# A change to a kernel

A Trainium2 kernel in raw Bass. Each change is traced through the code before it is run; then its result is given, and at the end why.

## The inputs

From the reference program:

~~~python
kernel_name = 'mk_rec_standalone_d1_rec_r8_ec5f32'
_drawn_inputs = setup_inputs
def setup_inputs(seed: int=0):
    np.random.seed(seed)
    _w = jnp.asarray
    def _rec_inputs():
        import jax
        import jax.numpy as jnp
        _rk = jax.random.key(seed)
        r_x0 = jax.random.bernoulli(jax.random.fold_in(_rk, 1), 1e-05, (1024, 12500)).astype(jnp.float32)
        r_x1 = jax.random.bernoulli(jax.random.fold_in(_rk, 2), 2e-05, (1024, 6250)).astype(jnp.float32)
        r_x2 = jax.random.bernoulli(jax.random.fold_in(_rk, 3), 5e-05, (1024, 2500)).astype(jnp.float32)
        r_x3 = jax.random.bernoulli(jax.random.fold_in(_rk, 4), 0.0001, (1024, 1250)).astype(jnp.float32)
        r_x4 = jax.random.bernoulli(jax.random.fold_in(_rk, 5), 0.0002, (1024, 625)).astype(jnp.float32)
        r_x5 = jax.random.bernoulli(jax.random.fold_in(_rk, 6), 0.0005, (1024, 250)).astype(jnp.float32)
        r_x6 = jax.random.bernoulli(jax.random.fold_in(_rk, 7), 0.001, (1024, 1000)).astype(jnp.float32)
        r_x7 = jax.random.bernoulli(jax.random.fold_in(_rk, 8), 0.002, (1024, 500)).astype(jnp.float32)
        r_x8 = jax.random.bernoulli(jax.random.fold_in(_rk, 9), 0.005, (1024, 200)).astype(jnp.float32)
        r_x9 = jax.random.bernoulli(jax.random.fold_in(_rk, 10), 0.01, (1024, 100)).astype(jnp.float32)
        return (r_x0, r_x1, r_x2, r_x3, r_x4, r_x5, r_x6, r_x7, r_x8, r_x9)
    r_x0, r_x1, r_x2, r_x3, r_x4, r_x5, r_x6, r_x7, r_x8, r_x9 = _rec_inputs()
    def _L0_rec_setup():
        import jax, jax.numpy as jnp
        import numpy as np
        VOCABS = [12500, 6250, 2500, 1250, 625, 250, 1000, 500, 200, 100]
        BATCH = 1024
        EMB_DIM = 64
        key = jax.random.key(seed)
        inp = {}
        for i, v in enumerate(VOCABS):
            key, k_idx, k_w = jax.random.split(key, 3)
            idx = jax.random.randint(k_idx, (BATCH,), 0, v)
            inp[f'x{i}'] = jax.nn.one_hot(idx, v, dtype=jnp.float32)
            inp[f'w{i}'] = jax.random.normal(k_w, (v, EMB_DIM), dtype=jnp.float32) * 0.05
        return inp
    _L0_rec_all = _L0_rec_setup()
    _L0_rec_in = {k: v for k, v in _L0_rec_all.items() if k in ('w0', 'w1', 'w2', 'w3', 'w4', 'w5', 'w6', 'w7', 'w8', 'w9')}
    del _L0_rec_all
    return {'r_x0': r_x0, 'r_x1': r_x1, 'r_x2': r_x2, 'r_x3': r_x3, 'r_x4': r_x4, 'r_x5': r_x5, 'r_x6': r_x6, 'r_x7': r_x7, 'r_x8': r_x8, 'r_x9': r_x9, 'L0_rec_w0': _L0_rec_in['w0'], 'L0_rec_w1': _L0_rec_in['w1'], 'L0_rec_w2': _L0_rec_in['w2'], 'L0_rec_w3': _L0_rec_in['w3'], 'L0_rec_w4': _L0_rec_in['w4'], 'L0_rec_w5': _L0_rec_in['w5'], 'L0_rec_w6': _L0_rec_in['w6'], 'L0_rec_w7': _L0_rec_in['w7'], 'L0_rec_w8': _L0_rec_in['w8'], 'L0_rec_w9': _L0_rec_in['w9']}
def setup_inputs(seed=0):
    import zlib
    import numpy as np
    out = dict(_drawn_inputs(seed))
    spreads = {}
    factors = {}
    for name, (base, spread) in spreads.items():
        noise = np.random.default_rng([zlib.crc32(name.encode()), seed]).standard_normal(out[name].shape)
        drawn = base * np.exp(spread * noise) if base else spread * noise
        out[name] = jnp.asarray(drawn.astype(out[name].dtype))
    for name, factor in factors.items():
        out[name] = (out[name] * factor).astype(out[name].dtype)
    return out
~~~

## The kernel

This version passes the check below. Lines that stand in the diff are not repeated here, as marked.

~~~python
# ... lines 1 to 3 stand in the diff
ALU = mybir.AluOpType
ACT = mybir.ActivationFunctionType
F32 = mybir.dt.float32
F32R = mybir.dt.float32r
U32 = mybir.dt.uint32
U8 = mybir.dt.uint8
BF16 = mybir.dt.bfloat16
I32 = mybir.dt.int32
P = 128
D = 64
BATCH = 1024
NB = BATCH // P
HALF = BATCH // 2
VOCABS = [12500, 6250, 2500, 1250, 625, 250, 1000, 500, 200, 100]
NT = len(VOCABS)
ROWS_OF = [-(-v // P) for v in VOCABS]
TILES = [tiles + 1 for tiles in ROWS_OF]
TAIL = [0] * NT
H = "halves"
FULL = [2, 2, 2, 2]
ORDER = [
    (8, [[1, 1]]),
    (9, [[1]]),
    (5, [[1, 1]]),
    (4, [[2, 1, 2]]),
    (7, [[2, 2]]),
    (3, [[2, 2], [2, 1, 2, 1]]),
# ... lines 31 to 37 stand in the diff
GROUP = sum(FULL)
LOAD = 4
RING = 20
LANDS = 16
SETS = 5
WHOLES = 3
PAIRS = 4
AHEAD = 3
COPY_AFTER, TURN_AFTER, TAKE_AFTER = 1, 2, 4
PROBE = 1.0 + 2.0 ** -20
class Chunk:
    def __init__(self, k, table, tile, n, at, half=None):
        self.k, self.table, self.tile, self.n, self.at = k, table, tile, n, at
        self.halves = (0, 1) if half is None else (half,)
        self.first, self.width = (half or 0) * HALF, len(self.halves) * HALF
        self.group = self.count = None
class Load:
    def __init__(self, i, table, tile, n, first, width, at):
        self.i, self.table, self.tile, self.n, self.at = i, table, tile, n, at
        self.first, self.width, self.length = first, width, n * width
        self.land, self.turn = i % LANDS, i // LANDS
class Count:
    def __init__(self, c, loads, chunks):
        self.c, self.loads, self.chunks = c, loads, chunks
        self.at, self.length = loads[0].at, sum(load.length for load in loads)
        for chunk in chunks:
            chunk.count = self
class Group:
    def __init__(self, g, place, table, tile, sizes, k):
        self.g, self.place, self.table, self.tile = g, place, table, tile
        self.whole, self.pair = g % WHOLES, g % PAIRS
        self.chunks, at = [], 0
# ... lines 70 to 77 stand in the diff
        for chunk in self.chunks:
            chunk.group = self
        self.tiles, self.end = at, k + len(self.chunks)
def plan():
    groups, k = [], 0
    for n, (table, lists) in enumerate(ORDER):
        tile = 0
        for sizes in lists:
            groups.append(Group(len(groups), n, table, tile, sizes, k))
            k, tile = groups[-1].end, tile + groups[-1].tiles
        assert tile == ROWS_OF[table] and (lists[-1][-1] == H) == (table == LAST)
    return groups
GROUPS = plan()
CHUNKS = [chunk for group in GROUPS for chunk in group.chunks]
NGROUPS, NCHUNKS = len(GROUPS), len(CHUNKS)
def plan_counts():
    lists = []
    for group in GROUPS:
# ... lines 96 to 103 stand in the diff
        lists.append(joined)
# ... lines 105 to 124 stand in the diff
            chunk.place, place = place, place + chunk.n * chunk.width
            chunk.load = max((load for load in own if load.at < place), key=lambda load: load.at)
# ... lines 127 to 140 stand in the diff
FLAG_MAX = P * sum(ROWS_OF) * BATCH
def due(k, after):
    return [n for n in range(NT - 1) if min(END[n] - 1 + after, NCHUNKS - 1) == k]
def rec_kernel(nc, xs, ws, out):
    x_dram = [x.rearrange("(p t) b -> p (t b)", p=P) for x in xs]
    w_dram = [w.rearrange("(p t) d -> p (t d)", p=P) for w in ws]
    with ExitStack() as ctx:
        def sb(name, shape, dt):
            return ctx.enter_context(nc.sbuf_tensor(name, shape, dt))
        def sem(name):
            return ctx.enter_context(nc.semaphore(name))
        sums = ctx.enter_context(nc.psum_tensor("sums", [P, NB, 512], F32))
        x_ring = sb("x_ring", [P, RING * BATCH], F32)
# ... lines 154 to 165 stand in the diff
        identity = sb("identity", [P, P], F32)
        probe = sb("probe", [P, 1], F32)
        probe_high = sb("probe_high", [P, 1], F32R)
        whole = [sb(f"whole{i}", [P, 2, GROUP, D], F32) for i in range(WHOLES)]
        high = [sb(f"high{i}", [P, GROUP, 2 * D], F32R) for i in range(PAIRS)]
        low = [sb(f"low{i}", [P, GROUP, 2 * D], F32R) for i in range(PAIRS)]
        turned = [sb(f"turned{i}", [P, BATCH], F32) for i in range(2)]
        total = sb("total", [P, BATCH], F32)
        weight = sb("weight", [P, 1], F32)
        results = sb("results", [P, NT + 1, NB, D], F32)
        w_landed = [sem(f"w_landed{i}") for i in range(WHOLES)]
        x_landed = [sem(f"x_landed{s}") for s in range(LANDS)]
        x_multiplied = sem("x_multiplied")
        ones_counted = sem("ones_counted")
        set_counted = sem("set_counted")
        squared = sem("squared")
        high_ready = sem("high_ready")
        probe_ready = sem("probe_ready")
        parts_ready = sem("parts_ready")
        constants = sem("constants")
        unit_ready = sem("unit_ready")
        sums_copied = sem("sums_copied")
        sums_turned = sem("sums_turned")
        emb_copied = sem("emb_copied")
        added = sem("added")
        total_turned = sem("total_turned")
# ... lines 192 to 200 stand in the diff
        flag_ready = sem("flag_ready")
        stored = sem("stored")
        gx_landed = sem("gx_landed")
        gw_landed = sem("gw_landed")
        gx_ready = sem("gx_ready")
        g_multiplied = sem("g_multiplied")
        g_added = sem("g_added")
        g_chain = sem("g_chain")
        g_done = sem("g_done")
# ... lines 210 to 217 stand in the diff
            return 2 * (n % 2) + half
# ... lines 219 to 228 stand in the diff
        g_weights = in_ring(4 * BATCH, 2 * D).rearrange("p (m d) -> p m d", m=2)
        @block.sync
        def _(sp):
            free = 0
            for load in LOADS:
                if load.free > free:
                    free = load.free
                    sp.wait_ge(ones_counted, free)
                    sp.wait_ge(set_counted, COUNTS[free - 1].chunks[-1].k + 1)
                at = load.tile * BATCH + load.first
                sp.dma_start(in_ring(load.at, load.length), x_dram[load.table][:, at:at + load.length]
                             ).then_inc(x_landed[load.land], 16)
            for n, (t, _) in enumerate(ORDER[:-1]):
                sp.wait_ge(emb_copied, n + 1)
                sp.dma_start(out[t + 1], results[:, t + 1, :, :]).then_inc(stored, 16)
# ... lines 244 to 253 stand in the diff
                        sp.wait_ge(g_multiplied, base + i + 1)
                        sp.dma_start(in_ring(0, BATCH), x_dram[t][:, bass.ds(i * BATCH, BATCH)]
                                     ).then_inc(gx_landed, 16)
                        sp.dma_start(g_weights[:, 0, :], w_dram[t][:, bass.ds(i * D, D)]
                                     ).then_inc(gw_landed, 16)
                    base += ROWS_OF[t]
                sp.wait_ge(g_done, 1)
# ... lines 261 to 266 stand in the diff
                if group.g >= WHOLES:
                    act.wait_ge(parts_ready, group.g - WHOLES + 1)
                at = group.tile * D
                act.dma_start(whole[group.whole][:, 0, 0:group.tiles, :],
                              w_dram[group.table][:, at:at + group.tiles * D]
                              ).then_inc(w_landed[group.whole], 16)
            def square(group):
                act.wait_ge(w_landed[group.whole], 16 * (group.g // WHOLES + 1))
                w = whole[group.whole][:, :, 0:group.tiles, :]
                nc.scalar.activation(w[:, 1], w[:, 0], ACT.Square).then_inc(squared, 1)
            def count_set(chunk):
# ... lines 278 to 287 stand in the diff
                    act.wait_ge(sums_turned, n - 1)
                    act.wait_ge(added, n - 1)
                at = summing(n, 0)
                nc.scalar.activation(turned[n % 2][:, :].rearrange("p (a b) -> p a b", a=2),
                                     sums[:, at:at + 2, :], ACT.Copy).then_inc(sums_copied, 1)
            def copy_emb(n, t):
                act.wait_ge(sums_turned, n + 1)
                nc.scalar.activation(results[:, t + 1, :, :], turning(n), ACT.Copy
# ... lines 296 to 302 stand in the diff
                for c, chunk in enumerate(group.chunks):
                    count_set(chunk)
                    if c == min(1, len(group.chunks) - 1):
                        if group.g + AHEAD < NGROUPS:
                            load_w(GROUPS[group.g + AHEAD])
                    if c == min(2, len(group.chunks) - 1) and group.g + AHEAD - 1 < NGROUPS:
                        square(GROUPS[group.g + AHEAD - 1])
                    for n in due(chunk.k, COPY_AFTER):
# ... lines 311 to 335 stand in the diff
            act.wait_ge(flag_added, 1)
# ... lines 337 to 343 stand in the diff
            def weigh():
                pool.wait_ge(added, NT - 1)
                nc.gpsimd.tensor_scalar(total[:, :], total[:, :], weight[:, 0:1], None, ALU.mult
                                        ).then_inc(total_weighted, 1)
            adds_after = {}
            for n in range(NT - 1):
                ready = min(END[n] - 1 + COPY_AFTER, NCHUNKS - 1)
                at = min(CHUNKS[ready].group.g + AHEAD - 1, NGROUPS - 1)
                adds_after[at] = adds_after.get(at, []) + [n]
            for group in GROUPS:
                g = group.g
                w, first = whole[group.whole][:, :, 0:group.tiles, :], part_of(group, high)
# ... lines 356 to 374 stand in the diff
                        pool.wait_ge(added, n)
                        nc.gpsimd.tensor_tensor(total[:, :], total[:, :], turned[n % 2][:, :], ALU.add
                                                ).then_inc(added, 1)
# ... lines 378 to 390 stand in the diff
                group, n = chunk.group, chunk.group.place
                pe.wait_ge(set_counted, chunk.k + 1)
                if chunk.k == BEGIN[n] and n >= 2:
                    pe.wait_ge(sums_copied, n - 1)
                x = is_set[chunk.k % SETS]
                for t in range(chunk.n):
                    for part in (low, high):
                        w = part[group.pair][:, chunk.at + t, :]
                        first = chunk.k == BEGIN[n] and t == 0 and part is low
                        for half in chunk.halves:
                            at = t * chunk.width + half * HALF - chunk.first
                            last = nc.tensor.matmul(sums[:, summing(n, half), :], w,
# ... lines 403 to 430 stand in the diff
                        if n >= 2:
# ... lines 432 to 457 stand in the diff
            with pe.If(odd != 0):
                with pe.Fori(0, sum(ROWS_OF)) as i:
                    pe.wait_ge(gx_landed, 16 * (i + 1))
                    pe.wait_ge(gw_landed, 16 * (i + 1))
                    pe.wait_ge(gx_ready, 2 * (i + 1))
                    for b in range(NB):
                        block_b = slice(b * P, (b + 1) * P)
                        nc.tensor.matmul(sums[:, b, 0:D], in_ring(0, BATCH)[:, block_b],
                                         g_weights[:, 0, :], start=True, stop=True,
                                         skip_group_check=True)
                        last = nc.tensor.matmul(sums[:, b, D:2 * D], in_ring(BATCH, BATCH)[:, block_b],
                                                g_weights[:, 1, :], start=False, stop=True,
                                                skip_group_check=True)
                    last.then_inc(g_multiplied, 1)
        @block.vector
        def _(dve):
# ... lines 474 to 524 stand in the diff
                steps = [0]
                def g_link(ins):
                    ins.then_inc(g_chain, 1)
                    steps[0] += 1
                    dve.wait_ge(g_chain, steps[0])
                emb_sum, q_total, fm = g_total[:, :, 0, :], g_total[:, :, 1, :], results[:, 0, :, :]
                dve.wait_ge(stored, 16 * (NT + 2))
                nc.vector.nop().then_inc(g_multiplied, 1)
                g_link(nc.vector.memset(g_total[:, :, :, :], 0.0))
                base = 0
                for t in range(NT):
                    emb = results[:, t + 1, :, :]
                    g_link(nc.vector.memset(emb, 0.0))
                    def add_tile(i):
                        dve.wait_ge(gx_landed, 16 * (base + i + 1))
                        dve.wait_ge(gw_landed, 16 * (base + i + 1))
                        x, w = in_ring(0, BATCH), g_weights[:, 0, :]
                        nc.vector.tensor_tensor(in_ring(BATCH, BATCH), x, x, ALU.mult
                                                ).then_inc(gx_ready, 1)
                        nc.vector.tensor_tensor(g_weights[:, 1, :], w, w, ALU.mult).then_inc(gx_ready, 1)
                        dve.wait_ge(g_multiplied, base + i + 2)
                        nc.vector.tensor_tensor(emb, emb, sums[:, :, 0:D], ALU.add)
                        nc.vector.tensor_tensor(q_total, q_total, sums[:, :, D:2 * D], ALU.add
                                                ).then_inc(g_added, 1)
                        dve.wait_ge(g_added, base + i + 1)
                    with dve.Fori(0, ROWS_OF[t]) as i:
                        add_tile(i)
                    base += ROWS_OF[t]
                    g_link(nc.vector.tensor_tensor(emb_sum, emb_sum, emb, ALU.add))
                g_link(nc.vector.tensor_tensor(fm, emb_sum, emb_sum, ALU.mult))
                g_link(nc.vector.tensor_tensor(fm, fm, q_total, ALU.subtract))
                nc.vector.tensor_scalar(fm, fm, 0.5, None, ALU.mult).then_inc(g_done, 1)
def kernel(**inputs):
    import numpy as _np
    import concourse.bacc as _bacc
    from concourse.bass_utils import run_bass_kernel_spmd as _run
    nc = _bacc.Bacc("TRN2", target_bir_lowering=False, num_devices=1)
    arrays, xs, ws = {}, [], []
    for i, (tiles, rows) in enumerate(zip(TILES, TAIL)):
        x, w = _np.asarray(inputs[f"r_x{i}"]), _np.asarray(inputs[f"L0_rec_w{i}"])
        full = P * (tiles - 1)
        x = _np.pad(x.T, ((0, full + rows - VOCABS[i]), (0, 0)))
        w = _np.pad(w, ((0, full + P - VOCABS[i]), (0, 0)))
        w = _np.concatenate([w[:full].reshape(P, tiles - 1, D), w[full:].reshape(P, 1, D)], 1)
        for name, a, aps in ((f"in_x{i}_dram", x, xs), (f"in_w{i}_dram", w.reshape(P * tiles, D), ws)):
            a = _np.ascontiguousarray(a)
            arrays[name] = a
            aps.append(nc.dram_tensor(name, a.shape, F32, kind="ExternalInput").ap())
    out = nc.dram_tensor("out_0_dram", (NT + 1, P, NB, D), F32, kind="ExternalOutput").ap()
    rec_kernel(nc, xs, ws, out)
    r = _run(nc, [arrays], core_ids=[0])
    got = r.results[0]["out_0_dram"]
    return _np.ascontiguousarray(got.transpose(2, 1, 0, 3).reshape(BATCH, (NT + 1) * D))
~~~

## The check

Each version is built for the chip and then run in the instruction-level simulator with its race detector on. The run must end, and the outputs must be finite and agree with the reference within bounds. A version can fail by a data race, a semaphore race, a deadlock, NaN or inf, wrong values, a read of memory that it has not written, or a refusal by the build. The simulator fills memory that was never written with NaN and refuses most reads of bytes that still belong to an earlier tile.

## Change 1, to the kernel above

~~~diff
--- before.py
+++ after.py
@@ -1,3 +1,4 @@
+import itertools
 from contextlib import ExitStack
 import concourse.bass as bass
 from concourse import mybir
@@ -31,7 +32,7 @@
     (1, [FULL] * 5 + [[2, 1, 2, 1], [2, 1]]),
     (6, [FULL]),
     (0, [FULL] * 12 + [[2]]),
-    (2, [FULL, [2, 2, 2], [1, 1, 1, 1, H]]),
+    (2, [FULL, [2, 2, 2, 1], [1, 1, 1, H]]),
 ]
 LAST = ORDER[-1][0]
 CHUNK = max(FULL)
@@ -70,8 +71,8 @@
         for n in sizes:
             if n == H:
                 n = 2
-                for half in range(2):
-                    self.chunks.append(Chunk(k + len(self.chunks), table, tile + at, 1, at, half))
+                for half, i in itertools.product(range(2), range(n)):
+                    self.chunks.append(Chunk(k + len(self.chunks), table, tile + at + i, 1, at + i, half))
             else:
                 self.chunks.append(Chunk(k + len(self.chunks), table, tile + at, n, at))
             at += n
@@ -96,8 +97,7 @@
         joined = []
         for chunk in group.chunks:
             most = 2 if group.g >= NGROUPS - 2 else LOAD
-            if joined and (sum(c.n for c in joined) + chunk.n > most or
-                           len(chunk.halves) < len(joined[0].halves)):
+            if joined and (sum(c.n for c in joined) + chunk.n > most or len(chunk.halves) == 1):
                 lists.append(joined)
                 joined = []
             joined.append(chunk)
@@ -105,20 +105,15 @@
     loads, counts, at = [], [], 0
     for chunks in lists:
         one = chunks[0]
-        if len(one.halves) == 1:
-            parts = [(one.tile, 1), (one.tile + 1, 1)]
-        elif one.group.g == NGROUPS - 1:
+        if one.group.g == NGROUPS - 1:
             parts = [(chunk.tile, chunk.n) for chunk in chunks]
         else:
             parts = [(one.tile, sum(chunk.n for chunk in chunks))]
-        length = sum(n for _, n in parts) * BATCH
-        at = 0 if at + length > RING * BATCH else at
+        at = 0 if at + sum(n for _, n in parts) * one.width > RING * BATCH else at
         own = []
-        for first in range(0, BATCH, one.width):
-            for i, (tile, n) in enumerate(parts):
-                here = at + first + sum(m for _, m in parts[:i]) * BATCH
-                own.append(Load(len(loads) + len(own), one.table, tile, n, first, one.width, here))
-        at += length
+        for tile, n in parts:
+            own.append(Load(len(loads) + len(own), one.table, tile, n, one.first, one.width, at))
+            at += own[-1].length
         counts.append(Count(len(counts), own, chunks))
         place = own[0].at
         for chunk in chunks:
@@ -127,14 +122,15 @@
         for load in own:
             load.count = counts[-1]
         loads += own
-    counts[-1].loads.sort(key=lambda load: load.at)
     for load in loads:
         had = [other.count for other in loads[:load.i] if other.land == load.land or
                other.at < load.at + load.length and load.at < other.at + other.length]
         load.free = max([count.c + 1 for count in had] + [0])
     return loads, counts
 LOADS, COUNTS = plan_counts()
-FINAL = COUNTS.pop()
+MASKED = COUNTS.pop(-5)
+for c, count in enumerate(COUNTS):
+    count.c = c
 NCOUNTS = len(COUNTS)
 BEGIN = [min(g.chunks[0].k for g in GROUPS if g.place == n) for n in range(NT)]
 END = [max(g.end for g in GROUPS if g.place == n) for n in range(NT)]
@@ -154,12 +150,10 @@
         is_set = [sb(f"is_set{i}", [P, CHUNK * BATCH], F32R) for i in range(SETS)]
         is_one = [sb(f"is_one{i}", [P, LOAD * BATCH], U8) for i in range(2)]
         one_counts = sb("one_counts", [P, NCOUNTS], F32)
-        set_counts = sb("set_counts", [P, NCHUNKS + 1], F32)
-        one_sum = sb("one_sum", [P, 1], F32)
-        set_sum = sb("set_sum", [P, 1], F32)
-        odd_sum = sb("odd_sum", [P, 1], F32)
+        set_counts = sb("set_counts", [P, 2, NCOUNTS + 1], F32)
         inexact = sb("inexact", [P, 1], F32)
-        minus_ones = sb("minus_ones", [P, 1], BF16)
+        minus_ones = sb("minus_ones", [P, 1], F32)
+        minus_ones_bf16 = sb("minus_ones_bf16", [P, 1], BF16)
         flag_sum = sb("flag_sum", [1, 1], F32)
         odd_flag = sb("odd_flag", [1, 1], I32)
         ones = sb("ones", [P, 1], F32)
@@ -192,9 +186,7 @@
         total_weighted = sem("total_weighted")
         squared_sum = sem("squared_sum")
         fm_ready = sem("fm_ready")
-        sums_counted = sem("sums_counted")
-        pieces_ready = sem("pieces_ready")
-        half_multiplied = sem("half_multiplied")
+        probe_checked = sem("probe_checked")
         masked = sem("masked")
         flag_added = sem("flag_added")
         odd_summed = sem("odd_summed")
@@ -210,8 +202,6 @@
         block = ctx.enter_context(nc.Block())
         def in_ring(at, length):
             return x_ring[:, at:at + length]
-        def upper(words):
-            return words.bitcast(BF16).rearrange("p (e h) -> p e h", h=2)[:, :, 1]
         def part_of(group, part):
             return part[group.pair][:, 0:group.tiles, :].rearrange("p t (m d) -> p m t d", m=2)
         def summing(n, half):
@@ -219,10 +209,8 @@
         def turning(n):
             return sums[:, 4 + n % 2, :].rearrange("p (b d) -> p b d", d=D)
         turned_total = sums[:, 6:8, :].rearrange("p a (b m d) -> p (a b) m d", m=2, d=D)
-        last_ones = is_one[NCOUNTS % 2][:, :].bitcast(BF16)
+        mask = results[:, 0, :, :].rearrange("p b d -> p (b d)").bitcast(BF16)
         flag_terms = turned[(NT - 1) % 2][0:1, 0:HALF]
-        pieces = results[:, 0, :, :].rearrange("p b d -> p (b d)")[:, 0:6 * D].rearrange(
-            "p (i e) -> p i e", i=3)
         halves = (slice(0, NB // 2), slice(NB // 2, NB))
         half_squared = turned[NT % 2][:, 0:NB * D].rearrange("p (b d) -> p b d", d=D)
         g_total = in_ring(2 * BATCH, 2 * NB * D).rearrange("p (b m d) -> p b m d", m=2, d=D)
@@ -244,10 +232,12 @@
             for half, blocks in enumerate(halves):
                 sp.wait_ge(fm_ready, half + 1)
                 sp.dma_start(out[0][:, blocks, :], results[:, 0, blocks, :]).then_inc(stored, 16)
+            sp.wait_ge(emb_copied, NT + 1)
+            sp.dma_start(out[LAST + 1], results[:, LAST + 1, :, :]).then_inc(stored, 16)
             sp.wait_ge(flag_ready, 1)
             odd = sp.value_load(odd_flag[0:1, 0:1], min_val=0, max_val=FLAG_MAX)
-            sp.wait_ge(stored, 16 * (NT + 2))
             with sp.If(odd != 0):
+                sp.wait_ge(stored, 16 * (NT + 2))
                 base = 0
                 for t in range(NT):
                     with sp.Fori(0, ROWS_OF[t]) as i:
@@ -261,6 +251,7 @@
                 for n in range(NT + 1):
                     sp.dma_start(out[n], results[:, n, :, :]).then_inc(stored, 16)
                 sp.wait_ge(stored, 16 * (NT + 2) + 16 * (NT + 1))
+            sp.wait_ge(stored, 16 * (NT + 2))
         @block.scalar
         def _(act):
             def load_w(group):
@@ -278,10 +269,11 @@
                 act.wait_ge(x_landed[chunk.load.land], 16 * (chunk.load.turn + 1))
                 if chunk.k >= SETS:
                     act.wait_ge(x_multiplied, chunk.k - SETS + 1)
-                length = chunk.n * chunk.width
+                length, c = chunk.n * chunk.width, NCOUNTS if chunk.count is MASKED else chunk.count.c
                 nc.scalar.activation(
-                    is_set[chunk.k % SETS][:, 0:length], in_ring(chunk.place, length).bitcast(U32),
-                    ACT.Sign, accum_out=set_counts[:, chunk.k:chunk.k + 1]).then_inc(set_counted, 1)
+                    is_set[chunk.k % SETS][:, 0:length], in_ring(chunk.place, length).bitcast(U32), ACT.Sign,
+                    accum_out=set_counts[:, chunk.count.chunks.index(chunk), c:c + 1]
+                    ).then_inc(set_counted, 1)
             def copy_sums(n):
                 act.wait_ge(x_multiplied, END[n])
                 if n >= 2:
@@ -296,7 +288,7 @@
                                      ).then_inc(emb_copied, 1)
             for group in GROUPS[:AHEAD]:
                 load_w(group)
-            act.wait_ge(constants, 8)
+            act.wait_ge(constants, 9)
             for group in GROUPS[:AHEAD - 1]:
                 square(group)
             for group in GROUPS:
@@ -311,25 +303,22 @@
                         copy_sums(n)
                     for n in due(chunk.k, TAKE_AFTER):
                         copy_emb(n, ORDER[n][0])
-            for load in FINAL.loads[2:]:
-                act.wait_ge(x_landed[load.land], 16 * (load.turn + 1))
-            act.wait_ge(x_multiplied, NCHUNKS - SETS + 1)
-            nc.scalar.activation(is_set[NCHUNKS % SETS][:, 0:BATCH],
-                                 in_ring(FINAL.at + BATCH, BATCH).bitcast(U32), ACT.Sign,
-                                 accum_out=set_counts[:, NCHUNKS:]).then_inc(set_counted, 1)
             n = NT - 1
             act.wait_ge(sums_turned, n)
-            for half, blocks in enumerate(halves):
-                act.wait_ge(added, n + half + 1)
+            act.wait_ge(added, n)
+            for half in range(2):
+                act.wait_ge(x_multiplied, NCHUNKS - 2 * (1 - half))
                 nc.scalar.activation(turned[n % 2][:, half * HALF:(half + 1) * HALF],
                                      sums[:, summing(n, half), :], ACT.Copy).then_inc(sums_copied, 1)
+            for half, blocks in enumerate(halves):
                 act.wait_ge(total_turned, half + 1)
                 nc.scalar.activation(half_squared[:, blocks, :], turned_total[:, blocks, 0, :], ACT.Square,
                                      scale=0.5).then_inc(squared_sum, 1)
-            act.wait_ge(sums_turned, NT)
-            nc.scalar.activation(results[:, LAST + 1, :, :], turning(n), ACT.Copy).then_inc(emb_copied, 1)
-            act.wait_ge(emb_copied, NT)
-            act.dma_start(out[LAST + 1], results[:, LAST + 1, :, :]).then_inc(stored, 16)
+                if half == 0:
+                    act.wait_ge(sums_turned, n + 1)
+                    nc.scalar.activation(results[:, LAST + 1, blocks, :], turning(n)[:, blocks, :], ACT.Copy
+                                         ).then_inc(emb_copied, 1)
+            act.wait_ge(sums_turned, n + 2)
             act.wait_ge(odd_summed, 1)
             nc.scalar.activation(flag_terms, sums[0:1, summing(NT - 2, 0), :], ACT.Copy,
                                  accum_out=flag_sum[:, :]).then_inc(flag_added, 1)
@@ -337,7 +326,7 @@
             nc.scalar.activation(odd_flag[:, :], flag_sum[:, :], ACT.Copy).then_inc(flag_ready, 1)
         @block.gpsimd
         def _(pool):
-            pool.wait_ge(constants, 8)
+            pool.wait_ge(constants, 9)
             nc.gpsimd.affine_select(identity[:, :], identity[:, :], [[-1, P]], ALU.is_equal, 0.0, base=0,
                                     channel_multiplier=1).then_inc(unit_ready, 1)
             nc.gpsimd.tensor_copy(probe_high[:, :], probe[:, :]).then_inc(probe_ready, 1)
@@ -356,19 +345,10 @@
                 pool.wait_ge(squared, g + 1)
                 if g >= PAIRS:
                     pool.wait_ge(x_multiplied, GROUPS[g - PAIRS].end)
-                if g == NGROUPS - 1:
-                    nc.gpsimd.tensor_copy(pieces[:, 0, :].rearrange("p (m d) -> p m d", m=2),
-                                          whole[group.whole][:, :, group.tiles - 1, :]
-                                          ).then_inc(pieces_ready, 1)
                 nc.gpsimd.tensor_copy(first, w).then_inc(high_ready, 1)
                 pool.wait_ge(high_ready, g + 1)
                 nc.gpsimd.tensor_tensor(part_of(group, low), w, first.bitcast(F32),
                                         ALU.subtract).then_inc(parts_ready, 1)
-                if g == NGROUPS - 1:
-                    for i in range(2):
-                        pool.wait_ge(pieces_ready, i + 1)
-                        nc.gpsimd.tensor_tensor(pieces[:, i + 1, :], pieces[:, i, :], upper(pieces[:, i, :]),
-                                                ALU.subtract).then_inc(pieces_ready, 1)
                 for n in adds_after.get(g, []):
                     pool.wait_ge(sums_copied, n + 1)
                     if n:
@@ -378,13 +358,10 @@
                     else:
                         nc.gpsimd.tensor_copy(total[:, :], turned[n % 2][:, :]).then_inc(added, 1)
             weigh()
-            for half in range(2):
-                for load in FINAL.loads[2 * half:2 * half + 2]:
-                    pool.wait_ge(x_landed[load.land], 16 * (load.turn + 1))
-                pool.wait_ge(ones_counted, NCOUNTS - 1)
-                nc.gpsimd.tensor_scalar(last_ones[:, half * BATCH:(half + 1) * BATCH],
-                                        in_ring(FINAL.at + half * BATCH, BATCH), 1.0, None, ALU.is_equal
-                                        ).then_inc(masked, 1)
+            for load in MASKED.loads:
+                pool.wait_ge(x_landed[load.land], 16 * (load.turn + 1))
+            nc.gpsimd.tensor_scalar(mask[:, :], in_ring(MASKED.at, BATCH), 1.0, None, ALU.is_equal
+                                    ).then_inc(masked, 1)
         @block.tensor
         def _(pe):
             def multiply(chunk):
@@ -403,28 +380,22 @@
                                                     x[:, at:at + HALF], start=first, stop=False,
                                                     skip_group_check=True)
                 last.then_inc(x_multiplied, 1)
-            def multiply_last(half):
-                load = FINAL.loads[2 + half]
-                pe.wait_ge(x_landed[load.land], 16 * (load.turn + 1))
-                pe.wait_ge(pieces_ready, 3)
-                for i in range(3):
-                    last = nc.tensor.matmul(sums[:, summing(NT - 1, half), :], upper(pieces[:, i, :]),
-                                            upper(in_ring(load.at, HALF)), start=False, stop=False,
-                                            skip_group_check=True)
-                return last
             def turn(n, blocks):
                 for b in range(blocks.start, blocks.stop):
                     last = nc.tensor.transpose(turning(n)[:, b, :], turned[n % 2][0:D, b * P:(b + 1) * P],
                                                identity[0:D, 0:D])
                 return last
-            pe.wait_ge(constants, 8)
+            flag = sums[0:1, summing(NT - 2, 0), :]
+            pe.wait_ge(constants, 9)
             pe.wait_ge(unit_ready, 1)
             for group in GROUPS:
                 pe.wait_ge(parts_ready, group.g + 1)
                 for chunk in group.chunks:
                     if chunk.k == NCHUNKS - 1:
-                        multiply_last(0).then_inc(half_multiplied, 1)
-                        multiply_last(1)
+                        pe.wait_ge(masked, 1)
+                        for i in range(2):
+                            nc.tensor.matmul(flag, minus_ones_bf16[:, :], mask[:, i * HALF:(i + 1) * HALF],
+                                             start=i == 0, stop=False, skip_group_check=True)
                     multiply(chunk)
                     for n in due(chunk.k, TURN_AFTER):
                         pe.wait_ge(sums_copied, n + 1)
@@ -432,26 +403,26 @@
                             pe.wait_ge(emb_copied, n - 1)
                         turn(n, slice(0, NB)).then_inc(sums_turned, 1)
             n = NT - 1
+            pe.wait_ge(emb_copied, n - 1)
             for half, blocks in enumerate(halves):
                 pe.wait_ge(added, n + half + 1)
                 for b in range(blocks.start, blocks.stop):
                     last = nc.tensor.transpose(turned_total[:, b, :, :], total[:, b * P:(b + 1) * P],
                                                identity[:, :])
                 last.then_inc(total_turned, 1)
-            pe.wait_ge(emb_copied, n - 1)
-            for half, blocks in enumerate(halves):
-                pe.wait_ge(sums_copied, n + half + 1)
-                last = turn(n, blocks)
-            last.then_inc(sums_turned, 1)
-            flag = sums[0:1, summing(NT - 2, 0), :]
-            for i in range(4):
-                pe.wait_ge(masked, i // 2 + 1)
-                nc.tensor.matmul(flag, minus_ones[:, :], last_ones[:, i * HALF:(i + 1) * HALF], start=i == 0,
+                if half == 0:
+                    pe.wait_ge(sums_copied, n + 1)
+                    turn(n, blocks).then_inc(sums_turned, 1)
+            pe.wait_ge(sums_copied, n + 2)
+            turn(n, halves[1]).then_inc(sums_turned, 1)
+            pe.wait_ge(probe_checked, 1)
+            nc.tensor.matmul(flag[:, 0:1], inexact[:, :], ones[:, :], start=False, stop=False,
+                             skip_group_check=True)
+            for i in range(2):
+                nc.tensor.matmul(flag[:, 0:NCOUNTS + 1], ones[:, :], set_counts[:, i, :], start=False,
                                  stop=False, skip_group_check=True)
-            pe.wait_ge(sums_counted, 4)
-            nc.tensor.matmul(flag[:, 0:1], inexact[:, :], ones[:, 0:1], start=False, stop=False,
-                             skip_group_check=True)
-            nc.tensor.matmul(flag[:, 0:1], odd_sum[:, :], ones[:, 0:1], start=False, stop=True,
+            pe.wait_ge(ones_counted, NCOUNTS)
+            nc.tensor.matmul(flag[:, 0:NCOUNTS], minus_ones[:, :], one_counts[:, :], start=False, stop=True,
                              skip_group_check=True).then_inc(odd_summed, 1)
             pe.wait_ge(flag_ready, 1)
             odd = pe.value_load(odd_flag[0:1, 0:1], min_val=0, max_val=FLAG_MAX)
@@ -474,51 +445,44 @@
             nc.vector.memset(ones[:, :], 1.0).then_inc(constants, 1)
             nc.vector.memset(identity[:, :], 1.0).then_inc(constants, 1)
             nc.vector.memset(minus_ones[:, :], -1.0).then_inc(constants, 1)
+            nc.vector.memset(minus_ones_bf16[:, :], -1.0).then_inc(constants, 1)
             nc.vector.memset(probe[:, :], PROBE).then_inc(constants, 1)
             nc.vector.memset(weight[0:D, :], 1.0).then_inc(constants, 1)
             nc.vector.memset(weight[D:, :], 0.5).then_inc(constants, 1)
             nc.vector.memset(one_counts[:, :], 0.0).then_inc(constants, 1)
-            nc.vector.memset(set_counts[:, :], 0.0).then_inc(constants, 1)
-            dve.wait_ge(constants, 8)
-            def count_ones(at, length, c):
+            nc.vector.memset(set_counts[:, :, :], 0.0).then_inc(constants, 1)
+            dve.wait_ge(constants, 9)
+            def count_ones(count):
+                c, length = count.c, count.length
+                for load in count.loads:
+                    dve.wait_ge(x_landed[load.land], 16 * (load.turn + 1))
                 if c >= 2:
                     dve.wait_ge(ones_counted, c - 1)
                 nc.vector.tensor_scalar(
-                    is_one[c % 2][:, 0:length], in_ring(at, length), 1.0, None, ALU.is_equal, ALU.add,
+                    is_one[c % 2][:, 0:length], in_ring(count.at, length), 1.0, None, ALU.is_equal, ALU.add,
                     accum_out=one_counts[:, c:c + 1]).then_inc(ones_counted, 1)
             dve.wait_ge(probe_ready, 1)
             nc.vector.tensor_scalar(inexact[:, :], probe_high[:, :].bitcast(F32), 1.0, None, ALU.not_equal
-                                    ).then_inc(sums_counted, 1)
-            for count in COUNTS:
-                for load in count.loads:
-                    dve.wait_ge(x_landed[load.land], 16 * (load.turn + 1))
-                count_ones(count.at, count.length, count.c)
+                                    ).then_inc(probe_checked, 1)
+            for count in COUNTS[:-1]:
+                count_ones(count)
             n = NT - 1
             dve.wait_ge(total_weighted, 1)
             for half in range(2):
-                if half == 0:
-                    dve.wait_ge(half_multiplied, 1)
-                else:
-                    dve.wait_ge(x_multiplied, NCHUNKS)
+                dve.wait_ge(x_multiplied, NCHUNKS - 2 * (1 - half))
                 at = slice(half * HALF, (half + 1) * HALF)
                 nc.vector.scalar_tensor_tensor(out=total[:, at], in0=sums[:, summing(n, half), :],
                                                scalar=weight[:, 0:1], in1=total[:, at], op0=ALU.mult,
                                                op1=ALU.add).then_inc(added, 1)
-                if half == 0:
-                    dve.wait_ge(ones_counted, NCOUNTS)
-                    nc.vector.tensor_reduce(one_sum[:, :], one_counts[:, :], mybir.AxisListType.X, ALU.add
-                                            ).then_inc(sums_counted, 1)
-            dve.wait_ge(set_counted, NCHUNKS + 1)
-            nc.vector.tensor_reduce(set_sum[:, :], set_counts[:, :], mybir.AxisListType.X, ALU.add
-                                    ).then_inc(sums_counted, 1)
-            dve.wait_ge(sums_counted, 3)
-            nc.vector.tensor_tensor(odd_sum[:, :], set_sum[:, :], one_sum[:, :], ALU.subtract
-                                    ).then_inc(sums_counted, 1)
+            count_ones(COUNTS[-1])
             for half, blocks in enumerate(halves):
                 dve.wait_ge(squared_sum, half + 1)
                 nc.vector.scalar_tensor_tensor(out=results[:, 0, blocks, :], in0=half_squared[:, blocks, :],
                                                scalar=2.0, in1=turned_total[:, blocks, 1, :],
                                                op0=ALU.mult, op1=ALU.subtract).then_inc(fm_ready, 1)
+            dve.wait_ge(sums_turned, n + 2)
+            nc.vector.tensor_copy(results[:, LAST + 1, halves[1], :], turning(n)[:, halves[1], :]
+                                  ).then_inc(emb_copied, 1)
             dve.wait_ge(flag_ready, 1)
             odd = dve.value_load(odd_flag[0:1, 0:1], min_val=0, max_val=FLAG_MAX)
             with dve.If(odd != 0):
~~~

### Trace

1. Hunks in order.
   - Imports add `itertools`. The `ORDER` entry for table 2 is re-split, and `H` now yields four one-tile half chunks.
   - `plan_counts` joins, loads and ring places are rewritten. `FINAL` is replaced by `MASKED = COUNTS.pop(-5)`, with `count.c` renumbered.
   - `set_counts` becomes `[P, 2, NCOUNTS+1]`. `minus_ones` is F32, and `minus_ones_bf16` and semaphore `probe_checked` are new.
   - `mask` aliases `results[:, 0]`, replacing `pieces` and `last_ones`.
   - SP: the store of table 2 moves there, and the `stored` waits move.
   - ACT: new accum column, `constants` 9, and the tail copies lose `act.wait_ge(added, n + half + 1)`.
   - Pool: pieces are removed and one mask op remains.
   - PE: mask matmuls into `flag` before the last chunk; `turn(9, ...)` is split in two, each part with an increment; new flag matmuls.
   - DVE: a ninth memset, `count_ones(count)`, the reductions removed, and a last `tensor_copy` of `turning(n)`.

2. Plan. Table 2 has 20 row tiles: 8 + (2+2+2+1) + (1+1+1+2) = 20, so the assert holds. With N = NCHUNKS, the product gives half 0 in N-4 and N-3, half 1 in N-2 and N-1. `x_multiplied >= N - 2` therefore means bank 2 (`summing(9,0)` = 2·1+0) is finished; bank 3 needs N. That index is right.

3. Counts. The last group's lists are [1,1], [1], [h], [h], [h], [h]. Position -5 is the single full-width tile, length 1024. Does the pop shift `load.free`? Only loads after MASKED could hold an index past it. Those are the four half loads: their land partner is 16 loads back and their ring overlap is with places reused from far earlier, both before MASKED. `COUNTS[free - 1]` stays right.

4. `chunk.count.chunks.index(chunk)` must be 0 or 1. FULL joins 2+2, [2,1,2,1] joins [2,1] twice, and [1,1] joins two. No list has three chunks. MASKED uses column NCOUNTS, and unused columns hold the memset zero. Nine memsets raise `constants` to 9, matching the three waits. PE has waited `set_counted` N through `multiply`, so its read of `set_counts` is ordered.

5. Mask. `results[:, 0]` is 512 fp32 words, hence 1024 bf16. Pool writes it and increments `masked`; PE waits 1, then reads. DVE overwrites it with fm after `x_multiplied >= N`, and PE's mask matmuls precede chunk N-1. Per the Trainium skill on TensorE, matmuls complete in program order, so this closes. Flag is bank 0, whose sums of n=8 were copied before `turn(8)` waited `sums_copied` 9. `start` on the first mask matmul clears bank 0 only, and its 512 columns cover the later narrower adds.

6. Could the `masked` wait close a cycle? Pool needs `added` 9, from copies of n=8 that ACT issues one chunk into place 9, plus the MASKED load. Neither needs chunk N-1. No deadlock there.

7. Semaphore totals.
   - `sums_turned`: 9 + 1 + 1 = 11 = n+2.
   - `emb_copied`: 9 + ACT 1 + DVE 1 = 11 = NT+1. DVE's comes after `squared_sum` 2, which ACT issues after its own copy.
   - `stored`: 9 + 2 + 1 = 12 transfers, 16·12.
   - `probe_checked`: 1.
   - `added`: Pool gives 9; DVE gives 10 and 11, only after `total_weighted`.
   These agree.

8. Flag arithmetic. Column sums are set counts minus one counts, the mask part is spread over 512 columns, and the ACT accumulator adds them all. For 0/1 inputs the total is 0. `flag_terms` overwrites `turned[1]` only after `sums_turned` 11, so PE has read it.

9. Tail copy of bank 2. Who else reads it then? ACT: `act.wait_ge(added, n)` (9), then `act.wait_ge(x_multiplied, NCHUNKS - 2 * (1 - half))`, N-2 for half 0, then Copy from `sums[:, summing(n, half), :]`, bank 2, all 128 partitions. DVE: `dve.wait_ge(total_weighted, 1)`, the same `x_multiplied` N-2, then `scalar_tensor_tensor` with `in0=sums[:, summing(n, half), :]`, also bank 2. The removed line `act.wait_ge(added, n + half + 1)` made ACT wait for DVE's increments 10 and 11. Now `added` 9 comes from Pool alone, and DVE waits on no `sums_copied`. Nothing orders the two reads, and both are released by one PE increment. Bank 3 repeats this at N. The Trainium skill on PSUM says two engines in one bank and quadrant collide even when both only read.

10. Bank 5 (`turning(9)` = 4+1). PE turns blocks 0-3 and increments `sums_turned` to 10. ACT waits 10 and copies `turning(n)[:, blocks, :]`, columns 0-255. PE goes on: `added` 11, transposes to bank 7, `pe.wait_ge(sums_copied, n + 2)`, then `turn(n, halves[1])` into columns 256-511 of the same bank. Both `sums_copied` increments come from ACT ops before its bank 5 copy, and PE's `emb_copied` wait is only for 8. So a PE write can meet an ACT read of one bank on partitions 0-127, disjoint bytes or not. No line closes this either; the former code turned both halves before the single increment.

11. DVE's copy of blocks 4-7 from bank 5: `sums_turned` 11 ends PE's writes, and `squared_sum` 2 follows ACT's copy on its FIFO queue. Ordered. In banks 6 and 7, DVE's fm for each half follows ACT's square of that half. PE's write of bank 7 during ACT's read of bank 6 is in a different bank.

12. Forecast. Values, counts, build rules and progress trace clean. Two PSUM bank overlaps remain without an ordering edge: ACT against DVE on banks 2 and 3, released by the same increment, and PE's write against ACT's read on bank 5. The first is met earliest and is most likely to coincide. The residual doubt is whether the detector reports same-bank accesses that share no written byte. A bank-conflict race is expected.

Verdict before the run: it fails with a data race (chance of passing: 32 in 100).

### Result

The version failed with a data race.

~~~text
PsumBankConflict: PSUM bank conflict (core 0): Activation READ(sums) and the earlier DVE READ(sums) both use PSUM bank 2, partitions 0-31, and nothing orders them: the earlier instruction is DVE instruction #70 and engine Activation is only synchronized with DVE instructions through #59.
Prior Instruction I-2453 : DVE TensorScalarPtr wait:S[x_multiplied]>=108 out=[dt.float32@total_set:[[1024, 128], [1, 512]]] in=[dt.float32@sums_set+1024:[[4096, 128], [1, 512]], dt.float32@weight_set:[[1, 128], [1, 1]], dt.float32@total_set:[[1024, 128], [1, 512]]] op0=AluOpType.mult reverse0=False op1=AluOpType.add reverse1=False apply_transpose=False is_tensor_scalar_addr=False is_scalar_tensor_tensor=True is_tensor_tensor_scan=False negate_second_output=False  update:S[added]++1
Current Instruction I-949 : ACT Activation wait:S[x_multiplied]>=108 out=[dt.float32@turned1_set:[[1024, 128], [1, 512]]] in=[dt.float32@sums_set+1024:[[4096, 128], [1, 512]], 0, 1, 0] func=ActivationFunctionType.Copy  update:S[sums_copied]++1
~~~

## Trying a fix

Step 9 holds: DVE #70 and ACT I-949 both wait x_multiplied>=108, NCHUNKS - 2, before reading bank 2. Restoring ACT's wait on added 10 and 11 separates both pairs. Step 10's bank 5 overlap needs PE to wait for emb_copied 10 before its second turn.

~~~diff
--- before.py
+++ after.py
@@ -308,5 +308,5 @@
             act.wait_ge(added, n)
             for half in range(2):
-                act.wait_ge(x_multiplied, NCHUNKS - 2 * (1 - half))
+                act.wait_ge(added, n + half + 1)
                 nc.scalar.activation(turned[n % 2][:, half * HALF:(half + 1) * HALF],
                                      sums[:, summing(n, half), :], ACT.Copy).then_inc(sums_copied, 1)
@@ -415,4 +415,5 @@
                     turn(n, blocks).then_inc(sums_turned, 1)
             pe.wait_ge(sums_copied, n + 2)
+            pe.wait_ge(emb_copied, n + 1)
             turn(n, halves[1]).then_inc(sums_turned, 1)
             pe.wait_ge(probe_checked, 1)
~~~

DVE raises added to 10 and 11 only after its reads, so ACT follows it on banks 2 and 3, and PE's matmuls stay covered through DVE. ACT's copy raises emb_copied to 10 after total_turned 1 and sums_turned 10, both already issued by PE, so no cycle closes. DVE's eleventh increment follows the second turn. A fault elsewhere in the change, hidden by this early stop, is the remaining risk. Chance of passing: 86 in 100.

The patched version passed the check.

The run confirms that the two waits together pass the check; the patched version was not run on a chip. They cure the fault, since each orders accesses that really share a bank. The overlap of ACT's and DVE's reads of one bank is given up, and so is that of PE's second turn with ACT's bank 5 copy. The bank 5 wait was not tested alone, and bank 3 and bank 5 were never reported. The printed lines show no other place to mend.

## Why change 1 failed

The deciding rule is in the Trainium skill on PSUM: two engines in one bank and quadrant need an order, even for two reads of it. Before the change, ACT's wait on DVE's increments of `added` supplied that order, and turning both halves before the single `sums_turned` increment kept PE out of bank 5 while ACT read it. A chip would be harmed if the accesses overlap: the skill reports error status 1004 and wrong data for colliding reads, ScalarE with VectorE included.

The trace in hindsight. The forecast was right, and step 9 decided it. The table lists add up to 2+1+2+3+2+6+26+4+49+15 = 110 chunks, which gives the printed 108 for N-2. Step 4 miscounts: four engines wait `constants` 9 (ACT, Pool, PE and DVE), not three; all four match the nine memsets, so its conclusion stands. The result settles step 12's doubt for two reads of one bank: the detector reports them. Step 10's bank 5 overlap holds by the printed lines but was not reported, and the patched version orders it, so no run shows whether the detector would have stopped there. Step 3's words on ring places "reused from far earlier" were asserted without computing the places; the patched version's pass shows no fault from them.

To carry over. When a tail is reordered so that one engine no longer waits for another's increment, list every PSUM bank and quadrant that both engines touch, reads included. Check that some wait still orders each pair, since one shared producer wait releases both and orders neither.
